# A change to a kernel

A Trainium2 kernel in raw Bass. Each change is traced through the code before it is run; then its result is given, and at the end why.

## The inputs

The reference program's inputs, by name, type and shape:

~~~text
x: float32 [1250, 1024]
src: int32 [40000]
dst: int32 [40000]
L0_gnn_W: float32 [1024, 1024]
L0_gnn_b: float32 [1024]
L0_ffn_Wm: float32 [1024, 1024]
L0_ffn_bm: float32 [1024]
L0_ffn_expert_emb: float32 [128, 16]
L0_ffn_W1: float32 [16, 128, 64]
L0_ffn_b1: float32 [16, 64]
L0_ffn_W2: float32 [16, 64, 128]
L0_ffn_b2: float32 [16, 128]
L0_ffn_Wo: float32 [1024, 1024]
L0_ffn_bo: float32 [1024]
L1_gnn_W: float32 [1024, 1024]
L1_gnn_a: float32 [1, 2048]
L1_ffn_router_w: float32 [1024, 8]
L1_ffn_w1: float32 [1024, 512]
L1_ffn_b1: float32 [512]
L1_ffn_w2: float32 [512, 1024]
L1_ffn_b2: float32 [1024]
L2_gnn_W: float32 [1024, 1024]
L2_gnn_b: float32 [1024]
L2_ffn_W_in: float32 [1024, 512]
L2_ffn_b_in: float32 [512]
L2_ffn_W_out: float32 [512, 1024]
L2_ffn_b_out: float32 [1024]
L3_gnn_rms_w: float32 [1024]
L3_gnn_W_down: float32 [1024, 256]
L3_gnn_Wl: float32 [256, 256]
L3_gnn_Wr: float32 [256, 256]
L3_gnn_att: float32 [4, 64]
L3_gnn_W_up: float32 [256, 1024]
L3_ffn_sg_w: float32 [256, 1024]
L3_ffn_su_w: float32 [256, 1024]
L3_ffn_sd_w: float32 [1024, 256]
L3_ffn_router_w: float32 [8, 1024]
L3_ffn_routing_bias: float32 [8]
L3_ffn_wg: float32 [8, 256, 1024]
L3_ffn_wu: float32 [8, 256, 1024]
L3_ffn_wd: float32 [8, 1024, 256]
~~~

## The kernel

This version passes the check below. Parts that the changes do not touch are left out, as marked.

~~~python
from contextlib import ExitStack
import concourse.bass as bass
from concourse import mybir
F32 = mybir.dt.float32
F16 = mybir.dt.float16
BF16 = mybir.dt.bfloat16
U16 = mybir.dt.uint16
I32 = mybir.dt.int32
ALU = mybir.AluOpType
ACT = mybir.ActivationFunctionType
AX_X = mybir.AxisListType.X
RMAX = bass.bass_isa.ReduceOp.max
P = 128
# ... lines 14 to 16 left out
DIM = 1024
# ... lines 18 to 20 left out
T = -(-NODES // P)
NP = T * P
K = DIM // P
LAST = NODES - (T - 1) * P
EP = 125
# ... lines 26 to 28 left out
HALF = 512
THIRD = [(0, 427), (427, 427), (854, 426)]
PART = [(0, 512), (512, 512), (1024, 256)]
# ... lines 32 to 37 left out
SPAN = EDGES // NC
# ... lines 39 to 44 left out
def wait(e, sem, value):
    if isinstance(value, int) and value <= 0:
        return
    e.wait_ge(sem, value)
def pairs(e, n, body, first=2, last=0):
# ... lines 50 to 57 left out
def singles(e, n, body, first=1, last=0):
# ... lines 59 to 65 left out
def program(nc, A, out):
# ... lines 67 to 73 left out
    with ctx:
# ... lines 75 to 78 left out
        def view(region, start, shape, dt):
            n = 1
            for s in shape:
                n *= s
            words = -(-n * SIZE[dt] // 4)
            ap = region[:, start // 4:start // 4 + words]
            if dt is not F32:
                ap = ap.bitcast(dt)[:, 0:n]
            if len(shape) == 2:
                ap = ap.rearrange("p (a b) -> p a b", a=shape[0])
            return ap
# ... lines 90 to 92 left out
        weights = both[:, 0:K * DIM]
# ... lines 94 to 97 left out
        xhat = sb("xhat", [P, DIM], F32)
        work = sb("work", [P, NP], F32)
        bias = sb("bias", [P, NP], F32)
        cols = sb("cols", [P, 3 * K + 4], F32)
# ... lines 102 to 105 left out
        w_h = view(weights, 0, [K, DIM], F16)
        w_l = view(weights, K * DIM * 2, [K, DIM], BF16)
        coef_h = [view(coef, b * NP * 4, [T, P], F16) for b in range(2)]
        coef_l = [view(coef, b * NP * 4 + NP * 2, [T, P], BF16) for b in range(2)]
        row_h = view(work, 0, [NP], F16)
        row_l = view(work, NP * 2, [NP], BF16)
        z = view(work, 0, [T, P], F32)
        hT_h = view(hidden, 0, [K, NP], F16)
        hT_l = view(hidden, K * NP * 2, [K, NP], BF16)
        fT = (view(hidden, 0, [F // P, NP], F16), view(hidden, F // P * NP * 2, [F // P, NP], BF16))
        half_a = (view(weights, 0, [K, F], F16), view(weights, K * DIM * 2, [K, F], BF16))
        half_b = (view(weights, K * F * 2, [F // P, DIM], F16), view(weights, K * DIM * 2 + K * F * 2, [F // P, DIM], BF16))
# ... lines 118 to 120 left out
        b2 = [(view(coef, at, [P], F16), view(coef, at + 256, [P], BF16)) for at in (8704, 9344)]
        emb_f = view(coef, 9216, [16], F32)
        emb = (view(coef, 9856, [2, 32], F16), view(coef, 9984, [2, 32], BF16))
        pick = [view(xhat, q * 2048, [K, P], F16) for q in range(2)]
        N3 = THIRD[0][1]
        hid = [(view(turned, b * K * N3 * 4, [K, N3], F16), view(turned, b * K * N3 * 4 + K * N3 * 2, [K, N3], BF16))
               for b in range(2)]
        at = 2 * K * N3 * 4
# ... lines 129 to 142 stand in the diff
        r_l = view(coef, 512, [T, 8], F32)
        r_e = view(coef, 832, [T, 8], F32)
        r_o = view(coef, 1152, [T, 8], F32)
# ... lines 146 to 155 left out
        nothing = view(hidden, 23552, [HALF], F16)
        dst16 = view(work, 0, [SPAN], F16)
        spans = view(work, 1024, [8], F32)
        spans_i = view(work, 1056, [8], I32)
        visit_f = view(work, 1088, [3], F32)
        visit_i = view(work, 1104, [3], I32)
        numbers = view(work, 1120, [11], I32)
        ident = sb("ident", [P, P], F32)
        ident16 = sb("ident16", [P, P], F16)
# ... lines 165 to 207 left out
        def late(shape, dt):
# ... lines 209 to 331 left out
        before = area("bias", [P], F16)
# ... lines 333 to 336 left out
        tiles_f = area("bias", [8], F32)
        tiles_i = area("bias", [2, 8], I32)
        tiles_end = area("bias", [8], F32)
        slots_before = area("bias", [8], F32)
        tile_no = area("bias", [TILES], F32)
        tile_expert = area("bias", [TILES], F32)
        meta_f = area("bias", [2], F32)
        meta = area("bias", [2 * TILES + 12], I32)
        tile_set = area("top", [2, TILES], F32)
        passed = area("top", [TILES, 8], F16)
        upto_sum = area("top", [8, 8], F32)
# ... lines 348 to 355 stand in the diff
        s_pad = sem("pad_cleared")
        s_edges = sem("edges_loaded")
        s_const = sem("constants_made")
# ... lines 359 to 392 left out
        s_cols = sem("columns_loaded")
        s_small = sem("small_weights_loaded")
        s_up = sem("up_unit_ready")
        s_up_free = sem("up_unit_free")
        s_up_h = sem("up_high_kept")
        s_emb = sem("small_weights_split")
        s_route0 = sem("logits_turn_step")
        s_logit = sem("logits_ready")
        s_lg = sem("logits_shifted")
        s_ex = sem("logits_exponentiated")
        s_gate = sem("gates_step")
        s_gm = sem("last_gates_kept")
# ... lines 405 to 489 left out
        LOADS = [
            ("L0_gnn_W", A["L0_gnn_W"], w_h, w_l, K, DIM, []),
            ("L0_ffn_Wm", A["L0_ffn_Wm"], w_h, w_l, K, DIM, [(s_out, T)]),
# ... lines 493 to 499 stand in the diff
            ("maxima_in", A["L2_ffn_W_inT"], w_max[:, 0:8], "max", F // P, DIM, [(s_upd, 3 * T)]),
            ("maxima_out", A["L2_ffn_W_out"], w_max[:, 8:16], "max", F // P, DIM, []),
            ("L2_gnn_W_a", A["L2_gnn_WT"][0:HALF, :], w_h[:, 0:K // 2, :], w_l[:, 0:K // 2, :], K // 2, DIM, [(s_up, 3 * K + 3 * F // P)]),
            ("L2_gnn_W_b", A["L2_gnn_WT"][HALF:DIM, :], w_h[:, K // 2:K, :], w_l[:, K // 2:K, :], K // 2, DIM, [(s_out, 6 * T)]),
            ("L2_ffn_W_in", A["L2_ffn_W_in"], half_a[0], "row", K, F, [(s_out, 7 * T), (s_wscale, 3)]),
            ("L2_ffn_W_out", A["L2_ffn_W_out"], half_b[0], "col", F // P, DIM, []),
            ("L3_gnn_W_down", A["L3_gnn_W_down"], down[0], down[1], K, HID, [(s_cols, 80)]),
            ("L3_gnn_Wl", A["L3_gnn_Wl"], wlr[0][:, :, 0:HID], wlr[1][:, :, 0:HID], 2, HID, []),
            ("L3_gnn_Wr", A["L3_gnn_Wr"], wlr[0][:, :, HID:2 * HID], wlr[1][:, :, HID:2 * HID], 2, HID, []),
            ("L3_gnn_W_up", A["L3_gnn_W_up"], w_upp[0], w_upp[1], 2, DIM, [(s_up, 3 * K + 6 * F // P)]),
# ... lines 510 to 512 left out
        for name, _, _, _, blocks, columns, _ in LOADS:
            n += blocks * max(1, columns // HALF)
            PARTS[name] = n
        SPLIT = n - sum(l[4] * max(1, l[5] // HALF) for l in LOADS if isinstance(l[3], str))
        def load_weights(e, store, first, end):
# ... lines 518 to 520 left out
            if store:
                wait(e, s_w, n)
            for name, dram, high, low, blocks, columns, free in LOADS[begin:names.index(end) if end else None]:
# ... lines 524 to 530 left out
                def body(h, name=name, n=n, skipped=skipped, high=high, low=low, src=src, width=width, per=per):
                    for b in range(2):
                        k, c = (h, b * width) if per == 2 else (h * 2 + b, 0)
                        m = n + h * 2 + b
                        part = (slice(None), ds(k, 1), slice(c, c + width))
# ... lines 536 to 541 left out
                        elif store and isinstance(low, str):
# ... lines 543 to 548 left out
                            e.tensor_tensor(high[part], flat, magic[:, 0:1].broadcast_to([P, width]), ALU.subtract).then_inc(s_wq, 1)
                            e.wait_ge(s_wq, q + 3)
                            e.sem_inc(s_w, 1)
                        elif store:
                            if name == "L3_gnn_W_down":
                                e.tensor_tensor(flat, flat, cols[:, k:k + 1].broadcast_to([P, width]), ALU.mult).then_inc(s_rms, 1)
                                e.wait_ge(s_rms, k + 1)
                            e.tensor_copy(high[part], flat).then_inc(s_wh, 1)
                            e.wait_ge(s_wh, h * 2 + (b + 1 + skipped))
                            e.tensor_tensor(low[part], flat, high[part], ALU.subtract).then_inc(s_w, 1)
                        else:
                            wait(e, s_w, m - 1)
                            e.dma_start(flat, src[part]).then_inc(s_stage[b], 16)
# ... lines 562 to 564 left out
        def wait_own(e, what, value):
            wait(e, what, value)
            if not isinstance(value, int):
                e.wait_ge(s_const, 1)
# ... lines 569 to 574 left out
        def load_part(e, store, at, src, row, c, high, low):
# ... lines 576 to 578 left out
            if store:
                e.wait_ge(s_stage[b], (nth + 1) * 16)
                e.tensor_copy(high, parts[b]).then_inc(s_wh, 1)
                e.wait_ge(s_wh, at + 1 - GU0 + SPLIT)
                e.tensor_tensor(low, parts[b], high, ALU.subtract).then_inc(s_w, 1)
            else:
                if later in (2, 3):
                    e.wait_ge(s_gu, U3)
                else:
                    e.wait_ge(s_w, at - (1 if later < 2 else 3))
# ... lines 589 to 598 left out
        def load_expert(e, store, n, first=0, end=12):
# ... lines 600 to 648 left out
        def _(sp):
# ... lines 650 to 714 left out
        def _(pool):
# ... lines 716 to 814 left out
        def _(act):
# ... lines 816 to 827 left out
            def keep_turned_high(i, base):
                wait_own(act, s_turned, base + i + 1)
                act.activation(xT_h[:, :, ds(i * P, P)], ps_turn, ACT.Copy).then_inc(s_turn_h, 1)
            def project_scaled(i, j, idx, scale):
                wait_own(act, s_out, idx * T + i + 1)
                act.activation(h_h[:, ds(i), :], ps_out[j], ACT.Copy, scale=scale[:, ds(i)]).then_inc(s_hh, 1)
            for name, at, n in (("L0_ffn_bm", 0, K), ("L0_ffn_b1", K, K), ("L1_ffn_b1", 2 * K, F // P),
                                ("L2_ffn_b_in", 2 * K + F // P, F // P)):
                act.dma_start(cols[:, at:at + n], A[name]).then_inc(s_cols, 16)
            wait_own(act, s_const, 1)
            act.dma_start(number_table, numbers).then_inc(s_visits_out, 16)
            act.dma_start(slot_table.rearrange("(n p) d -> p n d", p=P), xhat[:, :].unsqueeze(1).broadcast_to([P, TILES, DIM])).then_inc(s_visits_out, 16)
# ... lines 840 to 875 left out
            def row_high(w):
                if not (isinstance(w, int) and w == 0):
                    wait_own(act, s_rowt, 2 * w)
                act.activation(row_h, adj[:, ds(w), :], ACT.Copy).then_inc(s_row_h, 1)
            def coef_high(w, j):
# ... lines 881 to 883 left out
                act.activation(coef_h[j], bank[:, 6:8, :].bitcast(F16)[:, :, 0:5 * P], ACT.Copy).then_inc(s_coef_h, 1)
# ... lines 885 to 904 left out
            wait_own(act, s_out, 2 * T)
            act.dma_start(emb_f, A["L0_ffn_expert_emb"]).then_inc(s_small, 16)
# ... lines 907 to 946 stand in the diff
                    a, n = THIRD[c]
                    def gelu(j):
                        u = s * K + j
                        wait_own(act, s_unit, u + 1)
                        if not (first and jj == 0 and j < 3):
                            wait_own(act, s_hid, u - 2)
                        act.activation(unit[(jj * K + j) % 3][:, 0:n], bank[:, j % 2, 0:n], ACT.Gelu, bias=cols[:, K + j:K + j + 1]).then_inc(s_gelu, 1)
                    def high(j):
                        wait_own(act, s_gated, s * K + (j + 1))
                        if j == 0 and not (first and jj < 2):
                            wait_own(act, s_comb_mm, s - 1)
                        act.activation(hid[b][0][:, j, 0:n], unit[(jj * K + j) % 3][:, 0:n], ACT.Copy).then_inc(s_hid_h, 1)
                    gelu(0)
                    for j in range(1, K):
# ... lines 961 to 966 stand in the diff
                a, n = THIRD[c]
# ... lines 968 to 974 stand in the diff
                keep_before(i, 2 * T)
                std_of(i, 2 * T)
# ... lines 977 to 979 left out
            act.dma_start(cols[:, 0:K], A["L3_gnn_rms_w"]).then_inc(s_cols, 16)
            act.dma_start(bias[:, 0:DIM], A["L1_gnn_a"][:, 0:DIM].partition_broadcast(P)).then_inc(s_bias, 16)
            act.dma_start(work[:, 0:DIM], A["L1_gnn_a"][:, DIM:2 * DIM].partition_broadcast(P)).then_inc(s_bias, 16)
            def project1(i, j):
                wait_own(act, s_out, i + (3 * T + 1))
                act.activation(h_h[:, ds(i), :], ps_out[j], ACT.Copy).then_inc(s_hh, 1)
            pairs(act, T, project1)
            wait_own(act, s_al, 2)
            for c, (a, n) in enumerate(THIRD):
                last = act.activation(bias[:, a:a + n], bank[:, 4 + c, 0:n], ACT.Copy)
# ... lines 990 to 992 left out
            def coef1(i):
                wait_own(act, s_z, i + 1)
                act.activation(work[:, :], work[:, :], ACT.Exp, scale=-1.0, bias=shift[:, 0:1]).then_inc(s_ez, 1)
            def coef1_high(i, j):
# ... lines 997 to 999 left out
                act.activation(coef_h[j], z, ACT.Copy).then_inc(s_coef_h, 1)
# ... lines 1001 to 1003 left out
            def gather1(i, j, more=True):
                wait_own(act, s_neg, i + 1)
                act.activation(xhat[:, :], xhat[:, :], ACT.Exp).then_inc(s_eneg, 1)
                wait_own(act, s_eneg, 2 * i + 1)
                act.activation(xhat[:, :], xhat[:, :], ACT.Copy, bias=-1.0).then_inc(s_eneg, 1)
# ... lines 1009 to 1021 left out
            def up1(f):
                for c, (a, n) in enumerate(THIRD):
                    u = f * 3 + c
                    act.wait_ge(s_up, u + (3 * K + 1))
                    act.activation(spacer[:, 2:3], one16[:, 0:1], ACT.Copy)
                    act.activation(up_buf[c][:, 0:n], bank[:, c, 0:n], ACT.Gelu_apprx_tanh, bias=cols[:, ds(f + 2 * K)]).then_inc(s_up_free, 1)
                    wait_own(act, s_up_free, u + (3 * K + 1))
                    act.activation(fT[0][:, ds(f), a:a + n], up_buf[c][:, 0:n], ACT.Copy).then_inc(s_up_h, 1)
# ... lines 1030 to 1042 left out
            act.activation(w_row, bank[:, 7, 0:F], ACT.Copy).then_inc(s_wscale, 1)
            def project2(i, j):
                wait_own(act, s_sum, i + (3 * T + 1))
                act.activation(h_h[:, ds(i), :], ps_out[j], ACT.Copy, scale=dinv_out[:, ds(i)]).then_inc(s_hh, 1)
            wait_own(act, s_dinv, 2)
            pairs(act, T, project2)
            def coef2_high(i, j):
                if not isinstance(i, int) or i >= 2:
                    wait_own(act, s_out, i + (7 * T - 1))
                act.activation(coef_h[j], adj[:, :, ds(i * P, P)], ACT.Copy).then_inc(s_coef_h, 1)
            coef2_high(0, 0)
            def keep_turned(i, base):
                wait_own(act, s_turned, base + i + 1)
                act.activation(xT_f[:, :, ds(i * P, P)], ps_turn, ACT.Copy).then_inc(s_turn, 1)
# ... lines 1057 to 1181 left out
        def _(dve):
# ... lines 1183 to 1246 left out
            def stats(i, base, updated):
# ... lines 1248 to 1251 left out
                dve.bn_stats(bn[:, 1, :], x[:, ds(i), HALF:DIM].rearrange("p a n -> p (a n)")).then_inc(s_bn, 1)
# ... lines 1253 to 1255 left out
            def normalise(i, base):
# ... lines 1257 to 1259 left out
                wait(dve, s_turned, base + i)
                dve.tensor_scalar(xhat[:, :], x[:, ds(i), :], mv[:, 0:1], rstd[:, :], ALU.subtract, ALU.mult).then_inc(s_xhat, 1)
# ... lines 1262 to 1312 left out
                next_norm(i, 0, keep_turned_low)
            pairs(dve, T - 2, gather0)
            gather0(T - 2, 0)
# ... lines 1316 to 1325 stand in the diff
                dve.memset(emb[0], 0.0)
                link(dve.memset(emb[1], 0.0))
                for q in range(2):
                    last = dve.tensor_copy(emb[0][:, q, q * 16:(q + 1) * 16], emb_f)
# ... lines 1330 to 1337 left out
                for q in range(2):
                    last = dve.tensor_tensor(emb[1][:, q, q * 16:(q + 1) * 16], emb_f, emb[0][:, q, q * 16:(q + 1) * 16], ALU.subtract)
                last.then_inc(s_emb, 1)
                for q in range(2):
                    link(dve.tensor_scalar(b2[q][0], b2_f, part_scale[:, q:q + 1], None, ALU.mult))
                    last = dve.scalar_tensor_tensor(b2[q][1], b2_f, part_scale[:, q:q + 1], b2[q][0], ALU.mult, ALU.subtract)
                last.then_inc(s_emb, 1)
# ... lines 1345 to 1355 left out
                return row[:, 0:like.shape[2]].unsqueeze(1).broadcast_to([P, like.shape[1], like.shape[2]])
            def first_largest(v, top, found, best, scratch):
                link(dve.tensor_tensor(scratch, v, spread(top, v), ALU.is_equal))
# ... lines 1359 to 1378 stand in the diff
                link(dve.tensor_reduce(g_z[p], gates_g[p], AX_X, ALU.add))
                dve.reciprocal(g_z[p], g_z[p])
                link(dve.tensor_tensor(gates_g[p], gates_g[p], t_m[p], ALU.mult))
                dve.tensor_tensor(gates_g[p], gates_g[p], spread(g_z[p], lg[p]), ALU.mult).then_inc(s_gate, 1)
            def gates_low(p):
# ... lines 1384 to 1420 stand in the diff
                            dve.wait_ge(s_spread, u + 1)
                            dve.wait_ge(s_gelu, u + 1)
                            dve.tensor_tensor(unit[(jj * K + j) % 3][:, 0:n], unit[(jj * K + j) % 3][:, 0:n], bank[:, 2 + j % 2, 0:n], ALU.mult).then_inc(s_gated, 1)
                        if j > 0:
                            dve.wait_ge(s_hid_h, u)
                            dve.tensor_tensor(hid[b][1][:, j - 1, 0:n], unit[(jj * K + j - 1) % 3][:, 0:n], hid[b][0][:, j - 1, 0:n],
                                              ALU.subtract).then_inc(s_hid, 1)
# ... lines 1428 to 1434 stand in the diff
            def out0(i, j):
                dve.wait_ge(s_out, i + (2 * T + 1))
                dve.tensor_tensor(ps_out[j], ps_out[j], bias[:, 0:DIM], ALU.add).then_inc(s_sum, 1)
# ... lines 1438 to 1443 left out
            def project1(i, j):
# ... lines 1445 to 1447 left out
                dve.scalar_tensor_tensor(xhat[:, :], ps_out[j], 1.0, bias[:, 0:DIM], ALU.mult, ALU.mult, accum_out=al[:, ds(i)])
                dve.scalar_tensor_tensor(spare, ps_out[j], 1.0, work[:, 0:DIM], ALU.mult, ALU.mult, accum_out=ar[:, ds(i)])
# ... lines 1450 to 1465 left out
            def coef1_scores(i):
                wait(dve, s_coef, i + T)
# ... lines 1468 to 1481 left out
            def gather1(i, j, more=True):
# ... lines 1483 to 1489 left out
                dve.tensor_scalar(xhat[:, :], ps_out[j], rstd[:, :], 0.0, ALU.mult, ALU.min).then_inc(s_neg, 1)
# ... lines 1491 to 1493 left out
                dve.scalar_tensor_tensor(ps_out[j], ps_out[j], rstd[:, :], xhat[:, :], ALU.mult, ALU.max).then_inc(s_step1, 1)
# ... lines 1495 to 1508 left out
            def up1(f):
                for c, (a, n) in enumerate(THIRD):
                    dve.wait_ge(s_up_h, f * 3 + (3 * K + c + 1))
# ... lines 1512 to 1518 left out
            dve.wait_ge(s_logit, 2 * T)
# ... lines 1520 to 1689 left out
            def update_state(i, j, back):
# ... lines 1691 to 1699 left out
                for a in range(2):
                    last = dve.scalar_tensor_tensor(state[:, ds(w + a), :], state[:, ds(w + a), :], decay[v][:, a:a + 1], added[v % 2][:, a:a + 1, :],
# ... lines 1702 to 1847 left out
        def _(pe):
# ... lines 1849 to 1878 left out
            def product(to, lhs, rhs, first, last, blocks, terms=((0, 0), (1, 0), (0, 1))):
                mm = None
                for k in range(first, last):
                    for n, (a, b) in enumerate(terms):
                        mm = pe.matmul(to, lhs(k, a), rhs(k, b), start=(k == 0 and n == 0),
                                       stop=(k == blocks - 1 and n == len(terms) - 1))
                return mm
# ... lines 1886 to 1893 left out
            xT = (xT_h, xT_l)
            hT = (hT_h, hT_l)
            wt = (w_h, w_l)
# ... lines 1897 to 1899 left out
            def project_two(parts):
                for k in range(K):
                    pe.wait_ge(s_w, parts - 2 * (K - 1 - k))
                    for i in range(2):
                        for half in range(2):
                            for n, (a, b) in enumerate(((0, 0), (1, 0), (0, 1))):
                                mm = pe.matmul(bank[:, 2 * i + half, :], xT[a][:, k, i * P:(i + 1) * P], wt[b][:, k, half * HALF:(half + 1) * HALF],
                                               start=(k == 0 and n == 0), stop=(k == K - 1 and n == 2))
                        if k == K - 1:
                            mm.then_inc(s_out, 1)
# ... lines 1910 to 1920 left out
            def turn_row(w, low):
# ... lines 1922 to 1924 left out
                else:
                    pe.wait_ge(s_row_h, w + 1)
                    wait(pe, s_coef, w)
                row, dt, idt = (row_l, BF16, identb) if low else (row_h, F16, ident16)
                for s in range(T):
                    to = bank[:, 6 + s // 5, :].bitcast(dt)[:, (s % 5) * P:(s % 5 + 1) * P]
# ... lines 1931 to 1935 left out
            def gathered_counts(i, j, n_low, between, late, after):
                for half in range(2):
                    to, at = bank[:, 2 * j + half, :], slice(half * HALF, (half + 1) * HALF)
# ... lines 1939 to 1972 left out
            def up_unit(f, c, base, lhs, rhs, blocks, terms=((0, 0), (1, 0), (0, 1))):
                a, n = THIRD[c]
                if isinstance(f, int) and f == 0:
                    if base:
                        pe.wait_ge(s_up_free, base)
                else:
                    pe.wait_ge(s_up_free, f * 3 + (base + c - 2))
                product(bank[:, c, 0:n], lhs, lambda k, b: rhs(k, b, slice(a, a + n)), 0, blocks, blocks, terms).then_inc(s_up, 1)
# ... lines 1981 to 2025 stand in the diff
                    wait(pe, s_comb, s - 1)
                pe.wait_ge(s_hid, s * K + (j + 1))
                product(bank[:, 6 + b, 0:n], lambda k, a: w2[a][:, k, :], lambda k, c: hid[b][c][:, k, 0:n], j, j + 1, K + 1)
                if j == K - 1:
                    a0 = THIRD[third][0]
# ... lines 2031 to 2043 stand in the diff
                            pe.wait_ge(s_gelu, u - 1)
                        product(bank[:, j % 2, 0:n], lambda k, p: w1[p][:, j * P:(j + 1) * P],
                                lambda k, p: hT[p][:, ds(head), a:a + n].rearrange("p a n -> p (a n)"), 0, 1, 1).then_inc(s_unit, 1)
                        if not (first and jj == 0 and j < 2):
                            pe.wait_ge(s_gated, u - 1)
                        pe.matmul(bank[:, 2 + j % 2, 0:n], pick[jj // 3][:, j, :], gT[:, ds(hp), a:a + n].rearrange("p a n -> p (a n)"),
                                  start=True, stop=True).then_inc(s_spread, 1)
# ... lines 2051 to 2057 stand in the diff
            pe.wait_ge(s_w, PARTS["L0_ffn_Wo"])
            pe.wait_ge(s_comb, 3 * K)
            pe.wait_ge(s_gelu, 3 * K * K)
            pe.wait_ge(s_gated, 3 * K * K)
            def out0(i, j):
                if not isinstance(i, int) or i >= 2:
                    pe.wait_ge(s_upd, i + (T - 1))
                tile_row(j, lambda k, a: hT[a][:, k, ds(i * P, P)], lambda k, b: wt[b][:, k, :], K, None,
# ... lines 2066 to 2080 left out
            for c, (a, n) in enumerate(THIRD):
                mm = pe.matmul(bank[:, 4 + c, 0:n], ones[:, :], work[:, a:a + n], start=True, stop=True)
            mm.then_inc(s_al, 1)
# ... lines 2084 to 2107 left out
            def route1(t):
                product(bank[:, 7, ds(t * 8, 8)], lambda k, a: xT[a][:, k, ds(t * P, P)], lambda k, b: router[b][:, k, :],
                        0, K, K).then_inc(s_logit, 1)
            singles(pe, T, route1)
            pe.wait_ge(s_w, PARTS["L1_ffn_w2"])
            pe.wait_ge(s_up_free, 3 * K + 3 * F // P)
# ... lines 2114 to 2122 left out
            pe.matmul(bank[:, 7, 0:F], ones[:, :], work[:, 0:F], start=True, stop=True).then_inc(s_wscale, 1)
# ... lines 2124 to 2144 left out
            pe.wait_ge(s_up_free, 3 * K + 3 * F // P)
            for k in range(K):
                pe.wait_ge(s_q_l, k + 1)
                for c, (a, n) in enumerate(THIRD):
                    for b in range(2):
                        mm = pe.matmul(bank[:, c, 0:n], half_a[0][:, k, 0:P], hT[b][:, k, a:a + n], start=(k == 0 and b == 0),
# ... lines 2151 to 2159 left out
            for k in range(F // P):
                pe.wait_ge(s_hq_l, k + 1)
                for i in range(2):
                    for half in range(2):
                        for a in range(2):
                            mm = pe.matmul(bank[:, 2 * i + half, :], fT[a][:, k, i * P:(i + 1) * P], half_b[0][:, k, half * HALF:(half + 1) * HALF],
# ... lines 2166 to 2194 left out
            def attend(i, j, live):
                if live(0):
                    wait(pe, s_lk, visit(i, j, 1))
                    pe.wait_ge(s_rows, count(i, j, 0, 2, 2))
                    for f in range(2):
                        to = bank[:, j % 2 * 2 + f, 0:SPAN]
# ... lines 2201 to 2203 left out
                    for f in range(2):
                        for q in range(CHUNK):
                            to = bank[:, j % 2 * 2 + f, q * EP:(q + 1) * EP]
# ... lines 2207 to 2234 left out
            for k in range(2):
                for t in range(T):
                    at = k * T + t
# ... lines 2238 to 2259 left out
            def gate_up(unit3):
# ... lines 2261 to 2266 left out
                for to, at in ((4, 0), (6, HID)):
                    mm = product(bank[:, to + unit3 % 2, 0:n], lambda k, p: (gu_h, gu_l)[p][:, 1, k, at + f * P:at + (f + 1) * P],
# ... lines 2269 to 2276 left out
            for t in range(1, T):
                mm = pe.matmul(bank[:, 3, t * 8:T * 8], ones16, chosen[:, 0:(T - t) * 8], start=False, stop=t == T - 1)
# ... lines 2279 to 2291 left out
            def expert(i, j, live):
# ... lines 2293 to 2302 left out
                if live(1):
# ... lines 2304 to 2308 left out
                    for half in range(2):
                        mm = product(bank[:, 4 + 2 * b + half, :], lambda k, p: gatedT[b][p][:, k, :],
                                     lambda k, p: (dn_h, dn_l)[p][:, ds(side3), k, half * HALF:(half + 1) * HALF].rearrange("p a n -> p (a n)"), 0, 2, 2)
                    mm.then_inc(s_y, 1)
                if live(0):
                    pe.wait_ge(s_th, tile(i, j, 0, 2, 1))
                    for f in range(2):
                        mm = pe.transpose(bank[:, 2 + j, f * P:(f + 1) * P], gated[j][:, f * P:(f + 1) * P], ident[:, :])
# ... lines 2317 to 2369 left out
~~~

## The check

Each version is built for the chip and then run in the instruction-level simulator with its race detector on. The run must end, and the outputs must be finite and agree with the reference within bounds. A version can fail by a data race, a semaphore race, a deadlock, NaN or inf, wrong values, a read of memory that it has not written, or a refusal by the build. The simulator fills memory that was never written with NaN and refuses most reads of bytes that still belong to an earlier tile.

## Change 1, to the kernel above

~~~diff
--- before.py
+++ after.py
@@ -129,14 +129,20 @@
         gT = view(turned, at, [K // 2, NP], F16)
         up_buf = [view(work, a * 4, [n], F32) for a, n in THIRD]
         unit = [view(work, b * 1712, [N3], F32) for b in range(2)] + [view(turned, at + K // 2 * NP * 2, [N3], F32)]
-        groups = [n // P * K for _, n in PART]
-        lg = [view(work, 0, [n, 16], F32) for n in groups]
-        gate_parts = [view(work, 0, [n, 32], F16) for n in groups]
-        gates_g = [view(work, n * 64, [n, 16], F32) for n in groups]
-        t_m = [view(xhat, 0, [n, 16], F32) for n in groups[0:2]] + [view(work, 2048, [groups[2], 16], F32)]
-        t_c = [view(xhat, 2048, [n, 16], F32) for n in groups[0:2]] + [view(work, 3072, [groups[2], 16], F32)]
-        logits_now = [view(xhat, 2048, [n], F32) for _, n in PART[0:2]] + [view(work, 3072, [PART[2][1]], F32)]
-        g_m, g_z, g_c = ([view(work, at, [n], F32) for n in groups] for at in (4096, 4224, 4352))
+        G = 2 * T
+        G_AT, G_ROWS = (0, 96, 192, 256), (96, 96, 64, 64)
+        route_sets = [(work, 0, xhat, 0), (weights, 0, weights, 5120)]
+        def routed(make):
+            late = make(*route_sets[1])
+            early = make(*route_sets[0])
+            return [early, early, early, late]
+        lg = routed(lambda r, at, g, g_at: view(r, at, [G, 16], F32))
+        gate_parts = routed(lambda r, at, g, g_at: view(r, at, [G, 32], F16))
+        gates_g = routed(lambda r, at, g, g_at: view(r, at + 1280, [G, 16], F32))
+        t_m = routed(lambda r, at, g, g_at: view(r, at + 2560, [G, 16], F32))
+        t_c = routed(lambda r, at, g, g_at: view(r, at + 3840, [G, 16], F32))
+        logits_now = routed(lambda r, at, g, g_at: view(r, at + 2560, [HALF], F32))
+        g_m, g_z, g_c = (routed(lambda r, at, g, g_at, q=q: view(g, g_at + q * 128, [G], F32)) for q in range(3))
         spare = view(coef, 0, [DIM], F32)
         router_f = view(coef, 0, [K, 8], F32)
         router = (view(coef, 256, [K, 8], F16), view(coef, 384, [K, 8], BF16))
@@ -348,8 +354,8 @@
         gate2 = late([2, T], F32)
         route_bias = late([8], F32)
         bank = ctx.enter_context(nc.psum_tensor("bank", [P, 8, HALF], F32))
-        turned_gates = bank[0:64, 4:8, :].rearrange("p a b -> p (a b)").bitcast(F16).rearrange("p (a b) -> p a b", a=K)
-        turned_last = bank[0:64, 2, :].bitcast(F16).rearrange("p (a b) -> p a b", a=K // 2)
+        raw_logits = [(bank[:, 2, :], bank[:, 3, :])] * 3 + [(bank[:, 4, :], bank[:, 5, :])]
+        turned_gates = [bank[0:64, b:b + 2, :].rearrange("p a b -> p (a b)").bitcast(F16)[:, 0:NP] for b in (4, 6, 2, 4)]
         ps_out = [bank[:, 2 * b:2 * b + 2, :].rearrange("p a b -> p (a b)") for b in range(2)]
         ps_turn = bank[:, 4:6, :].rearrange("p a (b c) -> p (a b) c", c=P)
         s_x = sem("x_loaded")
@@ -493,7 +499,7 @@
             ("L0_ffn_W1", A["L0_ffn_W1"], w1[0].rearrange("p (a n) -> p a n", a=1), w1[1].rearrange("p (a n) -> p a n", a=1),
              1, DIM, [(s_out, 2 * T), (s_cnt, 3 * T)]),
             ("L0_ffn_W2", A["L0_ffn_W2"], w2[0], w2[1], K, P, []),
-            ("L0_ffn_Wo", A["L0_ffn_Wo"], w_h, w_l, K, DIM, [(s_up, 3 * K)]),
+            ("L0_ffn_Wo", A["L0_ffn_Wo"], w_h, w_l, K, DIM, [(s_up, 3 * K), (s_gm, 4)]),
             ("L1_gnn_W", A["L1_gnn_W"], w_h, w_l, K, DIM, [(s_out, 3 * T)]),
             ("L1_ffn_w1", A["L1_ffn_w1"], half_a[0], half_a[1], K, F, [(s_out, 4 * T)]),
             ("L1_ffn_w2", A["L1_ffn_w2"], half_b[0], half_b[1], F // P, DIM, []),
@@ -907,40 +913,42 @@
             for group in range(K):
                 act.dma_start(b2_f[group * 16:(group + 1) * 16, :], A["L0_ffn_b2"]).then_inc(s_small, 16)
             wait_own(act, s_cols, 64)
-            def mixed_high(c, f):
+            def mixed_high(f, c):
                 a, n = PART[c]
-                wait_own(act, s_up, c * K + f + 1)
-                act.activation(hT_h[:, f, a:a + n], bank[:, f % 2, 0:n], ACT.Identity, bias=cols[:, f:f + 1]).then_inc(s_up_h, 1)
+                u = f * 3 + c
+                wait_own(act, s_up, u + 1)
+                act.activation(hT_h[:, f, a:a + n], bank[:, u % 2, 0:n], ACT.Identity, bias=cols[:, f:f + 1]).then_inc(s_up_h, 1)
             def keep_logits(p):
                 wait_own(act, s_route0, 2 * p + 1)
-                if p == 2:
-                    wait_own(act, s_gate, 11)
-                act.activation(logits_now[p], bank[:, 2, 0:PART[p][1]], ACT.Copy).then_inc(s_route0, 1)
+                wait_own(act, s_gate, 6 * p - 3)
+                act.activation(logits_now[p][0:64, :], raw_logits[p][0][0:64, :], ACT.Copy)
+                act.activation(logits_now[p][64:96, 0:2 * P], raw_logits[p][0][64:96, 0:2 * P], ACT.Copy).then_inc(s_route0, 1)
             def exponentiate(p):
                 wait_own(act, s_gate, 6 * p + 1)
                 act.activation(gates_g[p], lg[p], ACT.Exp).then_inc(s_gate, 1)
             def gates_high(p):
                 wait_own(act, s_gate, 6 * p + 3)
                 act.activation(gate_parts[p][:, :, 0:16], gates_g[p], ACT.Copy).then_inc(s_gate, 1)
-            for c in range(3):
-                for f in range(K):
-                    mixed_high(c, f)
-                    if c and f == 1:
-                        keep_logits(c - 1)
-                    if c and f == 3:
-                        exponentiate(c - 1)
-                    if c and f == 6:
-                        gates_high(c - 1)
-            keep_logits(2)
+            def keep_gates(p):
+                wait_own(act, s_gate, 6 * p + 6)
+                act.activation(gT[0:64, p, :], turned_gates[p], ACT.Copy).then_inc(s_gm, 1)
+            for f in range(K):
+                p = f // 2 - 1
+                for c in range(3):
+                    mixed_high(f, c)
+                    if p >= 0:
+                        if f % 2 == 0 and c == 0:
+                            keep_logits(p)
+                        if f % 2 == 0 and c == 2:
+                            exponentiate(p)
+                        if f % 2 == 1 and c == 1:
+                            gates_high(p)
             wait_own(act, s_up, 3 * K)
-            wait_own(act, s_gate, 12)
-            for p in range(2):
-                a, n = PART[p]
-                act.activation(gT[0:64, :, a:a + n], turned_gates[:, p * (K // 2):(p + 1) * (K // 2), :], ACT.Copy).then_inc(s_gm, 1)
-                if p == 0:
-                    exponentiate(2)
-            gates_high(2)
-            def experts(hp, first=False):
+            keep_gates(0)
+            keep_gates(2)
+            keep_gates(1)
+            keep_logits(3)
+            def experts(hp, first=False, routes=False):
                 for jj in range(6):
                     s, b, c = hp * 6 + jj, jj % 2, jj % 3
                     head = hp * 2 + jj // 3
@@ -961,6 +969,12 @@
                         gelu(j)
                         high(j - 1)
                     high(K - 1)
+                    if first and jj == 1:
+                        exponentiate(3)
+                    if routes and jj == 0:
+                        gates_high(3)
+                    if routes and jj == 2:
+                        keep_gates(3)
                     if not (first and jj == 0):
                         comb_high(s - 1, 1 - b, (jj - 1) % 3, hp * 2 + (jj - 1) // 3)
             def comb_high(s, b, c, head):
@@ -968,7 +982,8 @@
                 wait_own(act, s_comb_mm, s + 1)
                 act.activation(hT_h[:, ds(head), a:a + n], bank[:, 6 + b, 0:n], ACT.Copy).then_inc(s_comb_h, 1)
             experts(0, True)
-            with act.Fori(1, K // 2) as hp:
+            experts(1, False, True)
+            with act.Fori(2, K // 2) as hp:
                 experts(hp)
             comb_high(3 * K - 1, 1, 2, K - 1)
             def out0(i, j):
@@ -1316,10 +1331,11 @@
             gather0(T - 1, 1, False)
             keep_turned_low(T - 1, T)
             dve.wait_ge(s_cols, 64)
-            def mixed_low(c, f):
+            def mixed_low(f, c):
                 a, n = PART[c]
-                dve.wait_ge(s_up_h, c * K + f + 1)
-                dve.scalar_tensor_tensor(hT_l[:, f, a:a + n], bank[:, f % 2, 0:n], cols[:, f:f + 1], hT_h[:, f, a:a + n],
+                u = f * 3 + c
+                dve.wait_ge(s_up_h, u + 1)
+                dve.scalar_tensor_tensor(hT_l[:, f, a:a + n], bank[:, u % 2, 0:n], cols[:, f:f + 1], hT_h[:, f, a:a + n],
                                          ALU.add, ALU.subtract).then_inc(s_up_free, 1)
             def split_small():
                 dve.wait_ge(s_small, 16 * (K + 1))
@@ -1359,20 +1375,22 @@
                 link(dve.tensor_tensor(scratch, scratch, along(rank, v), ALU.mult))
                 link(dve.tensor_reduce(best, scratch, AX_X, ALU.max))
                 link(dve.tensor_tensor(found, scratch, spread(best, v), ALU.is_equal))
-            def choose_first(p):
-                raw = bank[:, 3, 0:PART[p][1]].rearrange("p (g e) -> p g e", e=16)
-                dve.wait_ge(s_logit, (4, 8, 10)[p])
+            def shift_logits(p):
+                raw = raw_logits[p][1][:, 0:G * 16].rearrange("p (g e) -> p g e", e=16)
+                dve.wait_ge(s_logit, (3, 6, 8, 10)[p])
                 link(dve.tensor_reduce(g_m[p], raw, AX_X, ALU.max))
                 if p:
                     dve.wait_ge(s_gate, 6 * p)
                 dve.tensor_tensor(lg[p], raw, spread(g_m[p], lg[p]), ALU.subtract).then_inc(s_gate, 1)
                 dve.wait_ge(s_gate, 6 * p + 1)
+            def choose_first(p):
                 link(dve.memset(g_m[p], 0.0))
                 first_largest(lg[p], g_m[p], t_m[p], g_c[p], t_c[p])
-            def choose_second(p):
+            def drop_first(p):
                 dve.wait_ge(s_gate, 6 * p + 2)
                 link(dve.scalar_tensor_tensor(lg[p], t_m[p], -BIG, lg[p], ALU.mult, ALU.add))
                 link(dve.tensor_reduce(g_m[p], lg[p], AX_X, ALU.max))
+            def choose_second(p):
                 first_largest(lg[p], g_m[p], t_c[p], g_c[p], t_c[p])
                 link(dve.tensor_tensor(t_m[p], t_m[p], t_c[p], ALU.add))
             def weigh_gates(p):
@@ -1384,37 +1402,46 @@
                 dve.wait_ge(s_gate, 6 * p + 4)
                 link(dve.tensor_tensor(gates_g[p], gates_g[p], gate_parts[p][:, :, 0:16], ALU.subtract))
                 dve.tensor_scalar(gate_parts[p][:, :, 16:32], gates_g[p], GATE_LOW, None, ALU.mult).then_inc(s_gate, 1)
-            dve.wait_ge(s_cols, 64)
-            for c in range(3):
-                for f in range(K):
-                    mixed_low(c, f)
-                    if c == 0 and f == 2:
+            for f in range(K):
+                p = f // 2 - 1
+                for c in range(3):
+                    mixed_low(f, c)
+                    if f == 0 and c == 2:
                         split_small()
-                    if c and f == 2:
-                        choose_first(c - 1)
-                    if c and f == 4:
-                        choose_second(c - 1)
-                    if c and f == 5:
-                        weigh_gates(c - 1)
-                    if c and f == 6:
-                        gates_low(c - 1)
+                    if p >= 0:
+                        if f % 2 == 0 and c == 1:
+                            shift_logits(p)
+                            choose_first(p)
+                        if f % 2 == 0 and c == 2:
+                            drop_first(p)
+                            choose_second(p)
+                        if f % 2 == 1 and c == 0:
+                            weigh_gates(p)
+                        if f % 2 == 1 and c == 1:
+                            gates_low(p)
             make_pick()
             dve.wait_ge(s_up, 3 * K)
-            dve.memset(gT[64:P], 0.0)
-            choose_first(2)
-            choose_second(2)
-            weigh_gates(2)
-            gates_low(2)
-            dve.wait_ge(s_gate, 18)
-            dve.tensor_copy(gT[0:64, :, PART[2][0]:NP], turned_last).then_inc(s_gm, 1)
+            dve.memset(gT[64:P], 0.0).then_inc(s_emb, 1)
             def comb_low(s, b, c, head):
                 a, n = THIRD[c]
                 dve.wait_ge(s_comb_h, s + 1)
                 dve.tensor_tensor(hT_l[:, ds(head), a:a + n], bank[:, 6 + b, 0:n], hT_h[:, ds(head), a:a + n], ALU.subtract).then_inc(s_comb, 1)
-            def experts(hp, first=False):
+            def experts(hp, first=False, routes=False):
                 for jj in range(6):
                     s, b, c = hp * 6 + jj, jj % 2, jj % 3
                     a, n = THIRD[c]
+                    if first and jj == 1:
+                        shift_logits(3)
+                    if first and jj == 3:
+                        choose_first(3)
+                    if first and jj == 4:
+                        drop_first(3)
+                    if first and jj == 5:
+                        choose_second(3)
+                    if routes and jj == 0:
+                        weigh_gates(3)
+                    if routes and jj == 1:
+                        gates_low(3)
                     for j in range(K + 1):
                         u = s * K + j
                         if j < K:
@@ -1428,7 +1455,8 @@
                     if not (first and jj == 0):
                         comb_low(s - 1, 1 - b, (jj - 1) % 3, hp * 2 + (jj - 1) // 3)
             experts(0, True)
-            with dve.Fori(1, K // 2) as hp:
+            experts(1, False, True)
+            with dve.Fori(2, K // 2) as hp:
                 experts(hp)
             comb_low(3 * K - 1, 1, 2, K - 1)
             dve.wait_ge(s_bias, 32)
@@ -1981,45 +2009,45 @@
             pe.wait_ge(s_turn, 2 * T)
             pe.wait_ge(s_upd, T)
             pe.wait_ge(s_w, PARTS["L0_ffn_Wm"])
-            def mix(c, f):
+            def mix(f, c):
                 a, n = PART[c]
-                wait(pe, s_up_free, c * K + f - 1)
-                product(bank[:, f % 2, 0:n], lambda k, p: wt[p][:, k, f * P:(f + 1) * P], lambda k, p: xT[p][:, k, a:a + n], 0, K, K).then_inc(s_up, 1)
+                u = f * 3 + c
+                wait(pe, s_up_free, u - 1)
+                product(bank[:, u % 2, 0:n], lambda k, p: wt[p][:, k, f * P:(f + 1) * P], lambda k, p: xT[p][:, k, a:a + n], 0, K, K).then_inc(s_up, 1)
             def route(p):
-                a, n = PART[p]
-                pe.wait_ge(s_up_free, (p + 1) * K)
+                pe.wait_ge(s_up_free, 6 * (p + 1))
                 pe.wait_ge(s_emb, 1)
-                for pair in range(K // 2):
+                for part, (a, n) in enumerate(PART):
                     for q in range(2):
                         for m, (b, c) in enumerate(((0, 0), (1, 0), (0, 1))):
-                            mm = pe.matmul(bank[pair * 32:(pair + 1) * 32, 2, 0:n], emb[b][:, q, :], hT[c][:, pair * 2 + q, a:a + n],
+                            mm = pe.matmul(raw_logits[p][0][part * 32:(part + 1) * 32, 0:n], emb[b][:, q, :], hT[c][:, p * 2 + q, a:a + n],
                                            start=(q == 0 and m == 0), stop=(q == 1 and m == 2))
                 mm.then_inc(s_route0, 1)
             def turn_logits(p):
-                n = PART[p][1] // P
                 pe.wait_ge(s_route0, 2 * p + 2)
-                for t in range(n):
-                    mm = pe.transpose(bank[:, 3, t * P:(t + 1) * P], logits_now[p][:, t * P:(t + 1) * P], ident[:, :])
-                mm.then_inc(s_logit, n)
+                for j in range(4):
+                    mm = pe.transpose(raw_logits[p][1][:, G_AT[j]:G_AT[j] + G_ROWS[j]], logits_now[p][0:G_ROWS[j], j * P:(j + 1) * P],
+                                      ident[0:G_ROWS[j], 0:G_ROWS[j]])
+                mm.then_inc(s_logit, (3, 3, 2, 2)[p])
             def turn_gates(p):
                 pe.wait_ge(s_gate, 6 * p + 5)
-                for hp in range(K // 2):
-                    to = turned_gates[:, p * (K // 2) + hp, :] if p < 2 else turned_last[:, hp, :]
-                    for t in range(PART[p][1] // P):
-                        mm = pe.transpose(to[:, t * P:(t + 1) * P], gate_parts[p][:, t * K + hp * 2:t * K + hp * 2 + 2, :].rearrange("p a b -> p (a b)"), ident16[:, :])
+                for t in range(T):
+                    at = G_AT[t % 4] // 16 + t // 4 * 2
+                    mm = pe.transpose(turned_gates[p][:, t * P:(t + 1) * P], gate_parts[p][:, at:at + 2, :].rearrange("p a b -> p (a b)"), ident16[:, :])
                 mm.then_inc(s_gate, 1)
-            for c in range(3):
-                for f in range(K):
-                    mix(c, f)
-                    if c and f == 0:
-                        route(c - 1)
-                    if c and f == 2:
-                        turn_logits(c - 1)
-                if c:
-                    turn_gates(c - 1)
-            route(2)
-            turn_logits(2)
-            turn_gates(2)
+            for f in range(K):
+                p = f // 2 - 1
+                for c in range(3):
+                    mix(f, c)
+                    if p >= 0:
+                        if f % 2 == 0 and c == 0:
+                            route(p)
+                        if f % 2 == 0 and c == 1:
+                            turn_logits(p)
+                        if f % 2 == 1 and c == 2:
+                            turn_gates(p)
+            pe.wait_ge(s_gm, 1)
+            route(3)
             def expert_out(s, b, j, third, hp, odd):
                 n = THIRD[third][1]
                 if j == 0:
@@ -2031,13 +2059,17 @@
                     product(bank[:, 6 + b, 0:n], lambda k, a: b2[odd][a][:, :], lambda k, c: gT[:, ds(hp), a0:a0 + n].rearrange("p a n -> p (a n)"),
                             K, K + 1, K + 1, ((0, 0), (1, 0))).then_inc(s_comb_mm, 1)
             pe.wait_ge(s_w, PARTS["L0_ffn_W2"])
-            pe.wait_ge(s_emb, 2)
+            pe.wait_ge(s_emb, 3)
             pe.wait_ge(s_gm, 3)
-            def experts(hp, first=False):
+            def experts(hp, first=False, routes=False):
                 for jj in range(6):
                     s, b, c = hp * 6 + jj, jj % 2, jj % 3
                     head = hp * 2 + jj // 3
                     a, n = THIRD[c]
+                    if first and jj == 1:
+                        turn_logits(3)
+                    if routes and jj == 2:
+                        turn_gates(3)
                     for j in range(K):
                         u = s * K + j
                         if not (first and jj == 0 and j < 2):
@@ -2051,7 +2083,9 @@
                         if not (first and jj == 0):
                             expert_out(s - 1, 1 - b, j, (jj - 1) % 3, hp if jj else hp - 1, (jj - 1) % 6 // 3)
             experts(0, True)
-            with pe.Fori(1, K // 2) as hp:
+            experts(1, False, True)
+            pe.wait_ge(s_gm, 4)
+            with pe.Fori(2, K // 2) as hp:
                 experts(hp)
             for j in range(K):
                 expert_out(3 * K - 1, 1, j, 2, K // 2 - 1, 1)
~~~

### Trace

1. The diff in order, without judgement.
- Views: one early routing set (`work` 0, `xhat` 0) for p=0..2 and a late set (`weights` 0 and 5120) for p=3. G=20.
- PSUM: raw logits in banks 2/3, or 4/5 for p=3. Turned gates start at banks 4, 6, 2, 4.
- LOADS: Wo gains `(s_gm, 4)`.
- ACT: mixing order becomes f then c; `keep_logits`, `keep_gates` and experts(0)/(1) are changed.
- DVE: same order change; the choose steps are split, and the gT memset increments `s_emb`.
- PE: route is per head pair; `turn_logits`, `turn_gates`, `route(3)` and the waits `s_emb` 3 and `s_gm` 1/3/4 are new or changed.

2. Sizes. PART and THIRD give NP=1280, T=10; DIM // P gives K=8. `work` is 5120 B, so the set ends exactly at its end. The g vectors are 80 B at steps of 128. Late g vectors start at weights byte 5120, clear of t_c. The lambdas take four arguments and bind q by default, so the views form.

3. Layout of logits. `route` writes rows part*32..+32 of one bank with 512, 512 and 256 columns, starting at partitions 0, 32 and 64. The Trainium skill puts zero regions at bank × quadrant, so the three groups do not clear each other. `keep_logits` copies rows 0:64 in full and rows 64:96 for 256 columns. `turn_logits` j=0 takes rows 0:96, columns 0:128: tiles 0, 4, 8, to columns 0:96. j=1 gives tiles 1, 5, 9 at 96:192. j=2 gives 2, 6 at 192:256; j=3 gives 3, 7 at 256:320. All inputs are written, and all 320 columns on 128 partitions are filled.
For the reverse, `at = G_AT[t % 4] // 16 + t // 4 * 2`: t=0 gives 0, t=5 gives 6+2=8, t=9 gives 6+4=10, t=7 gives 16+2=18. Each matches. Identity 96×96 fits the 96-row input.

4. mix/free counts. u=f*3+c; bank u%2; PE waits `s_up_free` ≥ u-1, hence the low half of u-2 is finished. For u=2 that is 1, for u=12 it is 11, for u=23 it is 22. `route(p)` needs hT heads 2p and 2p+1, that is 6(p+1) units: 6, 12, 18, 24. Correct.

5. Do the interleaved waits form a cycle? Take p=0: PE does mix 6, route (waits free 6, supplied by DVE after u=5), mix 7, turn_logits (waits `s_route0` 2). ACT does high 6, then keep_logits, which needs route0 1, so 2 arrives. DVE does low 7, then waits `s_logit` 3. ACT after high 8 exponentiates on `s_gate` 1; mix 8 needs only free 7. DVE after low 8 waits gate 2. At f=3 weigh gives 3, gates_high after high 10 gives 4, gates_low after low 10 gives 5, and turn_gates after mix 11 gives 6. p=2 runs the same to 18, with logits 3, 6, 8. No cycle.

6. Is logits_now overwritten too soon? It lies over t_m and t_c. `wait_own(act, s_gate, 6 * p - 3)` is 3 for p=1 and 9 for p=2: weigh_gates(p-1) is done, the last reader of t_m. gates_low reads only gates_g and gate_parts. PE read the previous logits_now before `s_logit`, which DVE consumed earlier. For p=0 the value is -3 and `wait` returns; the earlier row_l bytes were read by PE before route(0), and matmuls complete in order. lg(p) is written after gate 6p, so PE has read the overlaid gate_parts. Closed.

7. Does an unsignalled first copy in `keep_logits` leave PE racing? Only the second carries the increment. The skill calls ScalarE's queue strict FIFO and ties an engine-attached increment to that instruction's completion; the passing code uses the same last-of-group form (`last` in split_small). That form stands accepted by the checker; no issue arises.

8. PSUM reuse. route(p+1) overwrites bank 2 after PE waited `s_route0` 2p+2. Bank 3 is rewritten after PE waited gate 6p+5, past DVE's raw read. turn_gates(2) writes banks 2/3 after gate 17, past both reads. turned_gates[0] uses 4/5, and `pe.wait_ge(s_gm, 1)` precedes `route(3)` into 4. ACT keeps 0, 2, 1 in order, so value 1 can only mean gates 0. Experts touch banks 2/3 and 6/7 after `s_gm` 3, when gates 2 and 1 are read. For p=3, turn_logits goes to bank 5 while ACT has finished bank 4, and turn_gates(3) reuses 4/5 after gate 23. 1280 f16 is 2560 B, two banks; tile 7 ends at 2048, so no transpose crosses.

9. Late set in `weights`. Its first writer is ACT keep_logits(3), after `s_up` 24, so PE has finished Wm. DVE too waits `s_up` 24. The next owner is Wo, whose free list now has `(s_gm, 4)`, raised by keep_gates(3) after gate 24, past every reader. The helper applying the free list is left out, but its entries serve the same role for other loads. Wo is not needed until out0, and experts(1) needs only W1/W2, so this wait blocks nothing required for value 4.

10. `work` and `xhat` against experts. unit[0] and unit[1] lie in `work` 0..3420; ACT waited gate 18 before the first gelu. make_pick overwrites xhat after gates_low(2), same engine, with g_z read before gate 15. gT memset and keep_gates wait `s_up` 24, so xT beneath is free. The removed DVE increment on `s_gm` had covered pick and memset; now the memset gives `s_emb` its third count and PE waits 3.

11. Late steps within experts. PE jj=1 turn_logits waits route0 8, given by ACT before experts. DVE jj=1 waits logit 10 and gives gate 19; ACT exponentiates at the end of jj=1 (20); DVE drops at jj=4. In experts(1), weigh at jj=0 gives 21, ACT end of jj=0 gives 22 before comb_high, DVE start of jj=1 gives 23, PE jj=2 gives 24, ACT end of jj=2 gives `s_gm` 4. Each supplier sits ahead of its consumer, and comb_low of jj=0 waits only on comb_high after 22. experts(0..2) read gT planes 0..2, while plane 3 is written in experts(1); PE waits 4 before the loop. Do combs destroy heads 6 and 7 before route(3) reads them? route(3) precedes experts on PE, and the first comb writes head 0. Closed.

12. The position of `rank` is in lines left out; printed lines give no conflict. The riskiest new access is the late set over Wm/Wo bytes, closed by `s_up` 24 before and `("s_gm", 4)` after; next is bank 4 reuse, closed by `pe.wait_ge(s_gm, 1)`. The forecast is a pass.

Verdict before the run: it passes the check (chance of passing: 82 in 100).

### Result

The version passed the check. It also gave the right result on a Trainium2 chip.

## Why change 1 passed

A near version failed with a semaphore race:

~~~text
SemaphoreRace: DVE (I-9424) increments semaphore 152:last_gates_kept from 3 to 4 and is not ordered after PE (I-17281)'s wait for it >= 2, which can be met by Activation (I-5834) (incremented it to 1), Activation (I-5836) (incremented it to 2) and also by Activation (I-5834) (incremented it to 1) and this update: on hardware the wait may pass after either.
~~~

From that version to this one:

~~~diff
--- before.py
+++ after.py
@@ -500,5 +500,5 @@
              1, DIM, [(s_out, 2 * T), (s_cnt, 3 * T)]),
             ("L0_ffn_W2", A["L0_ffn_W2"], w2[0], w2[1], K, P, []),
-            ("L0_ffn_Wo", A["L0_ffn_Wo"], w_h, w_l, K, DIM, [(s_up, 3 * K), (s_gm, 5)]),
+            ("L0_ffn_Wo", A["L0_ffn_Wo"], w_h, w_l, K, DIM, [(s_up, 3 * K), (s_gm, 4)]),
             ("L1_gnn_W", A["L1_gnn_W"], w_h, w_l, K, DIM, [(s_out, 3 * T)]),
             ("L1_ffn_w1", A["L1_ffn_w1"], half_a[0], half_a[1], K, F, [(s_out, 4 * T)]),
@@ -1422,5 +1422,5 @@
             make_pick()
             dve.wait_ge(s_up, 3 * K)
-            dve.memset(gT[64:P], 0.0).then_inc(s_gm, 1)
+            dve.memset(gT[64:P], 0.0).then_inc(s_emb, 1)
             def comb_low(s, b, c, head):
                 a, n = THIRD[c]
@@ -2047,5 +2047,5 @@
                         if f % 2 == 1 and c == 2:
                             turn_gates(p)
-            pe.wait_ge(s_gm, 2)
+            pe.wait_ge(s_gm, 1)
             route(3)
             def expert_out(s, b, j, third, hp, odd):
@@ -2060,6 +2060,6 @@
                             K, K + 1, K + 1, ((0, 0), (1, 0))).then_inc(s_comb_mm, 1)
             pe.wait_ge(s_w, PARTS["L0_ffn_W2"])
-            pe.wait_ge(s_emb, 2)
-            pe.wait_ge(s_gm, 4)
+            pe.wait_ge(s_emb, 3)
+            pe.wait_ge(s_gm, 3)
             def experts(hp, first=False, routes=False):
                 for jj in range(6):
@@ -2085,5 +2085,5 @@
             experts(0, True)
             experts(1, False, True)
-            pe.wait_ge(s_gm, 5)
+            pe.wait_ge(s_gm, 4)
             with pe.Fori(2, K // 2) as hp:
                 experts(hp)
~~~

The easiest place to break is `s_gm`, the count that frees banks 4 and 5. `turned_gates[0]` occupies them, and `route(3)` writes bank 4 next, so PE must know that `keep_gates(0)` has read them. Only ACT now raises `s_gm`, in the order `keep_gates(0)`, `keep_gates(2)`, `keep_gates(1)`, later `keep_gates(3)`. `pe.wait_ge(s_gm, 1)` can therefore be met only by the first, and `pe.wait_ge(s_gm, 3)` by all three.

In the near version `dve.memset(gT[64:P], 0.0).then_inc(s_gm, 1)` also counted there, and PE waited for 2. The memset waits for `s_up`, as ACT does, but nothing orders it with ACT's keeps or with that wait. The message gives the two ways to reach 2: both ACT increments, or one ACT increment plus DVE's. The deciding rule is this: an increment that a wait does not count, but that could help to meet it in place of those it counts, must be ordered after the wait or after the increments that it counts.

By the printed code either way includes `keep_gates(0)`, so bank 4 looks free in both; harm on a chip from the near version is unlikely (not run). Moving the memset to `s_emb` makes it the third DVE increment there, after the two of `split_small`, and `pe.wait_ge(s_emb, 3)` still orders it before the experts.

The trace in hindsight. The forecast was right. Step 8 decided it: "value 1 can only mean gates 0", joined with step 10, which moved the memset to the third count of `s_emb`. Recounted: `s_gm` 1 to 4 all from ACT, `s_gate` 24, `s_logit` 3, 6, 8, 10, and the late set from byte 0 to 5120 plus vectors.

One item of step 1 is false: it lists the wait for `s_gm` 3 among those "new or changed", while the diff leaves `pe.wait_ge(s_gm, 3)` as it was and changes only which increments reach it. Nothing later rests on that item.

Step 7 leans on a DVE helper, `split_small`, for a ScalarE question; the ScalarE FIFO rule it cites is the better support. Step 9 rests on the left-out code that applies the free list, and step 12 names the left-out position of `rank`. The pass settles these doubts for the checker, and the reported correct chip run shows no harm there. Step 12 ranked the late set above bank 4; the near failure lay in the semaphore guarding bank 4.

To carry over. When a change moves or adds increments on a semaphore shared by two engines, list for every intermediate wait value which sets of increments can reach it. Where only increments by engine instructions change the semaphore, as with `s_gm` here, a wait is clean if every increment that it does not count is ordered after the wait or after the increments that it counts, as when one engine's compute instructions alone raise the semaphore in order.
